# A change to a kernel

A Trainium2 kernel in Tile for eight cores. Each change is traced through the code before it is run; then its result is given, and at the end why.

## The inputs

From the reference program:

~~~python
kernel_name = 'mk_recurrent_d1_jaxref_r4_7b965c'
~~~

The reference program's inputs, by name, type and shape, before any split over the cores:

~~~text
L0_attn_x: bfloat16 [4, 1024, 256]
L0_attn_time_mix_k: bfloat16 [256]
L0_attn_time_mix_v: bfloat16 [256]
L0_attn_time_mix_r: bfloat16 [256]
L0_attn_time_decay: bfloat16 [256]
L0_attn_time_first: bfloat16 [256]
L0_attn_Wk: bfloat16 [256, 256]
L0_attn_Wv: bfloat16 [256, 256]
L0_attn_Wr: bfloat16 [256, 256]
L0_attn_Wo: bfloat16 [256, 256]
L0_attn_ln_w: bfloat16 [256]
L0_attn_ln_b: bfloat16 [256]
L0_ffn_router_weight: bfloat16 [8, 256]
L0_ffn_correction_bias: bfloat16 [8]
L0_ffn_w_gate: bfloat16 [8, 256, 128]
L0_ffn_w_up: bfloat16 [8, 256, 128]
L0_ffn_w_down: bfloat16 [8, 128, 256]
L0_ffn_sw_gate: bfloat16 [256, 128]
L0_ffn_sw_up: bfloat16 [256, 128]
L0_ffn_sw_down: bfloat16 [128, 256]
~~~

## The kernel

This version passes the check below.

~~~python
import contextlib
import concourse.bass as bass
from concourse import mybir
from concourse.libnrt import PhysicalAddress, get_dma_mask_from_physical, logical_to_physical_core_id
from concourse.masks import make_identity
F32 = mybir.dt.float32
BF = mybir.dt.bfloat16
ALU = mybir.AluOpType
AF = mybir.ActivationFunctionType
AX = mybir.AxisListType
ET = mybir.EngineType
EPS = 1e-5
def input_shard_spec():
    return {"L0_attn_x": (("core_a", "core_b"), "hbm", None)}
def route(arm, rank, src=None):
    base = arm.logical - arm.logical % 8
    phys = lambda r: logical_to_physical_core_id(base + r, arm.node_id_4, trn_type="TRN2")
    pd = phys(rank)
    pa = PhysicalAddress.from_phys(pd, node_id=arm.node_id_4)
    mask = get_dma_mask_from_physical(int(arm) % 128 if src is None else phys(src), pd)
    return dict(pid=pa.pnc, routing_id=pa.rid, dma_engine_mask=mask)
def arrivals(arm, rank, srcs):
    return sum(bin(route(arm, rank, r)["dma_engine_mask"]).count("1") for r in srcs)
def kernel(tc, ins, outs):
    nc = tc.nc
    with contextlib.ExitStack() as st:
        body(tc, nc, ins, outs[0], st)
def body(tc, nc, ins, out, st):
    V, S, P, T, Y = nc.vector, nc.scalar, nc.gpsimd, nc.tensor, nc.sync
    x = ins["L0_attn_x"][:, :, :].flatten_outer_dims()
    cp = st.enter_context(tc.sbuf_pool(name="const", bufs=1))
    wk = st.enter_context(tc.sbuf_pool(name="work", bufs=8))
    pt = st.enter_context(tc.psum_pool(name="pt", bufs=2))
    pm = st.enter_context(tc.psum_pool(name="pm", bufs=4))
    pf = st.enter_context(tc.psum_pool(name="pf", bufs=2))
    dp = st.enter_context(tc.tile_pool(name="dram", bufs=1, space=bass.MemoryType.DRAM))
    st.enter_context(tc.manual_schedule(engines={ET.PE, ET.Activation, ET.DVE, ET.Pool, ET.SP}))
    def sb(shape, name, dt=F32):
        return cp.tile(shape, dt, name=name)
    stp = [sb([128, 1], f"stp{d}") for d in range(2)]
    hal = sb([128, 2], "hal", BF)
    rec = sb([128, 8, 4, 256], "rec", BF)
    P.memset(hal[:], 0.0)
    wn = [sb([128, 2, 256], f"wn{i}", BF) for i in range(4)]
    vec = sb([128, 7, 2], "vec", BF)
    rwn = sb([8, 256], "rwn", BF)
    xt = [sb([128, 2, 256], f"xt{h}", BF) for h in range(2)]
    xj = lambda j: xt[j // 2][:, j % 2, :]
    cb = sb([128, 8], "cb", BF)
    sg, su = sb([128, 2, 128], "sg", BF), sb([128, 2, 128], "su", BF)
    wg, wu = sb([128, 8, 2, 128], "wg", BF), sb([128, 8, 2, 128], "wu", BF)
    sd, wd = sb([128, 256], "sd", BF), sb([128, 8, 256], "wd", BF)
    def ldw(i, nm, q=Y):
        q.dma_start(out=wn[i][:], in_=ins["L0_attn_" + nm][:, :].rearrange("(p k) c -> p k c", k=2))
    def ldv(i, nm, q=Y):
        q.dma_start(out=vec[:, i, :], in_=ins["L0_attn_" + nm][:].rearrange("(p k) -> p k", k=2))
    for j in range(4):
        Y.dma_start(out=xj(j), in_=x[128 * j:128 * j + 128, :])
    Y.dma_start(out=rwn[:], in_=ins["L0_ffn_router_weight"][:, :])
    ldw(0, "Wk")
    ldv(0, "time_mix_k")
    ldv(1, "ln_w")
    ldv(2, "ln_b")
    ldw(2, "Wr")
    Y.dma_start(out=cb[:], in_=ins["L0_ffn_correction_bias"][:].unsqueeze(0).broadcast_to([128, 8]))
    ldv(3, "time_mix_r")
    def ldgu(w, nm, lo, hi):
        Y.dma_start(out=w[:, lo:hi], in_=ins["L0_ffn_" + nm][lo:hi, :, :].rearrange("e (p k) i -> p e k i", k=2))
    ldgu(wg, "w_gate", 0, 8)
    ldgu(wu, "w_up", 0, 4)
    Y.dma_start(out=sg[:], in_=ins["L0_ffn_sw_gate"][:, :].rearrange("(p k) i -> p k i", k=2))
    Y.dma_start(out=su[:], in_=ins["L0_ffn_sw_up"][:, :].rearrange("(p k) i -> p k i", k=2))
    junk = sb([128, 512], "junk", BF)
    V.memset(junk[:], 0.0)
    e0 = sb([128, 4, 9], "e0")
    V.memset(e0[:, :, 8:9], 1e-20)
    ident = sb([128, 128], "ident", BF)
    make_identity(nc, ident[:])
    ones = sb([128, 128], "ones", BF)
    P.memset(ones[:], 1.0)
    mhalf = sb([128, 4], "mhalf")
    P.memset(mhalf[:], -0.5)
    ldv(4, "time_mix_v", P)
    ldv(5, "time_decay", P)
    ldv(6, "time_first", P)
    ldw(1, "Wv", P)
    ldw(3, "Wo", P)
    cc = st.enter_context(tc.collective(replica_groups=[list(range(8))], shared_outs=[stp[0][:], stp[1][:], hal[:], rec[:]], sems=8))
    even = nc.vector.partition_id() % 2 == 0
    dmy = sb([128, 1], "dmy")
    S.activation(dmy[:], junk[:, 0:1], AF.Sqrt)
    warm = pm.tile([128, 512], F32, name="mm")
    def heat(n):
        for _ in range(n):
            T.matmul(warm[:], junk[:, 0:128], junk[:], start=True, stop=True)
    vf = sb([128, 2, 2], "vf")
    mxk = sb([128, 2, 2], "mxk")
    mxr = sb([128, 2], "mxr")
    mxv = sb([128, 2], "mxv")
    wk_ = sb([128, 2, 2, 256], "wk", BF)
    wv = sb([128, 2, 256], "wv", BF)
    wr = sb([128, 2, 256], "wr", BF)
    wo = sb([128, 2, 256], "wo", BF)
    def wT(i, ps):
        for k in range(2):
            for r in range(2):
                T.transpose(ps[:, k, r * 128:(r + 1) * 128], wn[i][:, r, k::2], ident[:])
    def wev(k, w):
        S.activation(wk_[:, w, k, :], wps[:, k, :], AF.Identity, scale=mxk[:, w, k:k + 1])
    bst = sb([128, 4, 6], "bst")
    mv = sb([128, 4, 2], "mv")
    va = sb([128, 4], "va")
    rs = sb([128, 2, 4], "rs")
    xn = sb([128, 4, 256], "xn", BF)
    xr = sb([128, 4, 256], "xr", BF)
    xT = sb([128, 2, 512], "xT", BF)
    rwT = sb([128, 2, 8], "rwT", BF)
    heat(5)
    rps = pf.tile([128, 2, 8], BF, name="ffn")
    xps_ = []
    for h in range(2):
        xps = pt.tile([128, 2, 256], BF, name="tp")
        for j in range(2):
            for k in range(2):
                T.transpose(xps[:, k, j * 128:(j + 1) * 128], xj(2 * h + j)[:, k::2], ident[:])
        xps_.append(xps)
    S.copy(xT[:, :, 0:256], xps_[0][:])
    for k in range(2):
        T.transpose(rps[:, k, :], rwn[:, k::2], ident[0:8, 0:8])
    heat(1)
    rs1, rs2 = rs[:, 0, :], rs[:, 1, :]
    def xr_(j, eng=V):
        eng.tensor_scalar(xr[:, j, :], xj(j), mv[:, j, 0:1], rs2[:, j:j + 1], ALU.subtract, ALU.mult)
    def xn_(j):
        V.tensor_scalar(xn[:, j, :], xj(j), mv[:, j, 0:1], rs1[:, j:j + 1], ALU.subtract, ALU.mult)
    def var2(hs):
        V.tensor_scalar(va[:, hs], mv[:, hs, 1], 1.0 + EPS, EPS * EPS, ALU.mult, ALU.add)
        S.activation(va[:, hs], va[:, hs], AF.Sqrt)
    lo, hi2 = slice(0, 2), slice(2, 4)
    V.bn_stats(bst[:, 0, :], xj(0))
    V.bn_stats(bst[:, 1, :], xj(1))
    V.bn_aggr(mv[:, 0, :], bst[:, 0, :])
    V.bn_stats(bst[:, 2, :], xj(2))
    V.bn_aggr(mv[:, 1, :], bst[:, 1, :])
    V.bn_stats(bst[:, 3, :], xj(3))
    var2(lo)
    S.copy(xT[:, :, 256:512], xps_[1][:])
    V.bn_aggr(mv[:, 2, :], bst[:, 2, :])
    V.tensor_copy(rwT[:], rps[:])
    V.bn_aggr(mv[:, 3, :], bst[:, 3, :])
    V.reciprocal(rs2[:, lo], va[:, lo])
    var2(hi2)
    S.activation(dmy[:], junk[:, 0:1], AF.Silu)
    xr_(0)
    xr_(1)
    V.reciprocal(rs2[:, hi2], va[:, hi2])
    V.tensor_copy(mxk[:, 0, :], vec[:, 0, :])
    V.tensor_scalar(mxk[:, 1, :], vec[:, 0, :], -1.0, 1.0, ALU.mult, ALU.add)
    xr_(2)
    xr_(3)
    P.tensor_copy(vf[:], vec[:, 1:3, :])
    P.tensor_scalar(rs1[:], mv[:, :, 1], EPS, None, ALU.add)
    P.tensor_tensor(rs1[:], rs1[:], mhalf[:], ALU.pow)
    lg = pf.tile([128, 5, 8], F32, name="ffn")
    wkv = pt.tile([128, 4, 256], BF, name="tp")
    wps, vps = wkv[:, 0:2, :], wkv[:, 2:4, :]
    wT(0, wps)
    for k in range(2):
        T.matmul(lg[:, 4, :], ones[:], rwT[:, k, :], start=(k == 0), stop=(k == 1))
    for j in range(4):
        for k in range(2):
            T.matmul(lg[:, j, :], xT[:, k, j * 128:(j + 1) * 128], rwT[:, k, :], start=(k == 0), stop=(k == 1))
    wT(1, vps)
    rws, l1, sc, sfc = sb([128, 8], "rws"), sb([128, 4, 8], "l1"), sb([128, 4, 8], "sc"), sb([128, 4, 8], "sfc")
    l1r = sb([128, 4, 8], "l1r")
    bc_e = lambda ap: ap.unsqueeze(2).broadcast_to([128, 4, 8])
    bc_j = lambda ap: ap.unsqueeze(1).broadcast_to([128, 4, 8])
    V.tensor_scalar(wk_[:, 0, 0, :], wps[:, 0, :], mxk[:, 0, 0:1], None, ALU.mult)
    wev(0, 1)
    V.tensor_copy(rws[:], lg[:, 4, :])
    hc = sb([128, 2], "hc", BF)
    aT = sb([128, 2, 512], "aT", BF)
    nT = sb([128, 2, 512], "nT", BF)
    arp = [pm.tile([128, 512], BF, name="mm") for k in range(2)]
    wro = pt.tile([128, 4, 256], BF, name="tp")
    rps_r, ops = wro[:, 0:2, :], wro[:, 2:4, :]
    for j in range(4):
        for k in range(2):
            T.transpose(arp[k][:, j * 128:(j + 1) * 128], xr[:, j, k::2], ident[:])
    for j in range(4):
        T.transpose(ops[:, j // 2, j % 2 * 128:(j % 2 + 1) * 128], wn[3][:, j % 2, j // 2::2], ident[:])
    wT(2, rps_r)
    for k in range(2):
        V.tensor_scalar(aT[:, k, :], arp[k][:], vf[:, 0, k:k + 1], vf[:, 1, k:k + 1], ALU.mult, ALU.add)
    wev(1, 0)
    wev(1, 1)
    S.copy(wv[:], vps)
    V.tensor_tensor(l1[:], bc_j(rws[:]), bc_e(mv[:, :, 0]), ALU.mult)
    V.tensor_copy(hc[:], aT[:, :, 511])
    xn_(0)
    V.tensor_tensor(l1[:], lg[:, 0:4, :], l1[:], ALU.subtract)
    xn_(1)
    V.scalar_tensor_tensor(l1[:], l1[:], 1e-20, bc_e(rs1), ALU.add, ALU.mult)
    S.activation(sc[:], l1[:], AF.Silu)
    decay, first = sb([128, 2], "decay"), sb([128, 2], "first")
    tv, sl, sln = sb([128, 2, 2], "tv"), sb([128, 2, 2], "sl"), sb([128, 2, 2], "sln")
    xn_(2)
    xn_(3)
    V.reciprocal(l1r[:], l1[:])
    S.copy(wr[:], rps_r)
    df = [sb([128, 512], f"df{k}", BF) for k in range(2)]
    dfs = [sb([128, 512], f"dfs{k}", BF) for k in range(2)]
    xv_ = [sb([128, 512], f"xv{k}", BF) for k in range(2)]
    xq = [sb([128, 512], f"xq{k}", BF) for k in range(2)]
    dfr = [sb([128, 512], f"dfr{k}", BF) for k in range(2)]
    def diff(k):
        P.tensor_tensor(df[k][:, 1:512], aT[:, k, 1:512], aT[:, k, 0:511], ALU.subtract)
    diff(0)
    for arm in tc.SwitchCoreId([ET.Pool], n=512):
        r = arm.logical % 8
        if r % 2 == 0:
            cc.remote_dma(hal[:], hc[:], remote_sem=cc.sems[0], local_sem=cc.sems[7], **route(arm, r + 1))
        else:
            cc.wait_inc(cc.sems[0], arrivals(arm, r, [r - 1]), acquire=[hal[:]])
    P.tensor_copy(mxv[:], vec[:, 4, :])
    P.memset(wu[0:1, 4, 0, 0:1], 0.0)
    ldgu(wu, "w_up", 4, 8)
    diff(1)
    for k in range(2):
        P.tensor_tensor(df[k][:, 0:1], aT[:, k, 0:1], hal[:, k:k + 1], ALU.subtract)
    P.memset(wd[0:1, 0, 0:1], 0.0)
    Y.dma_start(out=wd[:], in_=ins["L0_ffn_w_down"][:, :, :].rearrange("e i h -> i e h"))
    Y.dma_start(out=sd[:], in_=ins["L0_ffn_sw_down"][:, :])
    P.tensor_scalar(dfs[1][:], df[1][:], mxv[:, 1:2], None, ALU.mult)
    Kp = [pm.tile([128, 512], F32, name="mm") for d in range(2)]
    def kmain(k, d):
        dd = slice(d * 128, (d + 1) * 128)
        T.matmul(Kp[d][:], wk_[:, 0, k, dd], aT[:, k, :], start=(k == 0), stop=False, skip_group_check=True)
        T.matmul(Kp[d][:, 1:512], wk_[:, 1, k, dd], aT[:, k, 0:511], start=False, stop=False, skip_group_check=True)
    kmain(0, 0)
    kmain(0, 1)
    kmain(1, 0)
    kmain(1, 1)
    nps = pf.tile([128, 2, 512], BF, name="ffn")
    for k in range(2):
        for j in range(4):
            T.transpose(nps[:, k, j * 128:(j + 1) * 128], xn[:, j, k::2], ident[:])
    for d in range(2):
        for k in range(2):
            T.matmul(Kp[d][:, 0:1], wk_[:, 1, k, d * 128:(d + 1) * 128], hal[:, k:k + 1], start=False, stop=(k == 1), skip_group_check=True)
    hhs = {}
    def gu(j, u, mid=None, evac=None):
        tsl = slice(j * 128, (j + 1) * 128)
        es = [8] if u == 2 else range(4 * u, 4 * u + 4)
        n = len(es)
        gp = pm.tile([128, 4, 128], F32, name="mm")
        up = pm.tile([128, 4, 128], F32, name="mm") if u < 2 else gp[:, 1:2, :]
        for dst, w, ws in ((gp, wg, sg), (up, wu, su)):
            if mid is not None and dst is up:
                mid()
            for q, e in enumerate(es):
                for k in range(2):
                    lw = ws[:, k, :] if e == 8 else w[:, e, k, :]
                    T.matmul(dst[:, q, :], lw, nT[:, k, tsl], start=(k == 0), stop=(k == 1))
        a = wk.tile([128, 4, 128], BF, name="a")
        hh = wk.tile([128, 4, 128], BF, name="hh" if u < 2 else "hs")
        hhs[j, u] = hh
        us = wk.tile([128, 4, 128], BF, name="us") if evac is not None else up
        return (lambda: S.activation(a[:, 0:n, :], gp[:, 0:n, :], AF.Silu), lambda: S.copy(us[:], up[:]),
                lambda: (evac or V).tensor_tensor(hh[:, 0:n, :], a[:, 0:n, :], us[:, 0:n, :], ALU.mult))
    def cmul(j, u, eng):
        hcb = wk.tile([128, 4, 128], BF, name="hcb")
        eng.tensor_tensor(hcb[:], hhs[j, u][:], cB[:, j, 4 * u:4 * u + 4, :], ALU.mult)
        hhs[j, u] = hcb
    ffns = {}
    def down(j):
        ffns[j] = pf.tile([128, 256], F32, name="ffn")
        for e in [8] + list(range(8)):
            hh = hhs[j, 2] if e == 8 else hhs[j, e // 4]
            T.matmul(ffns[j][:], hh[:, 0 if e == 8 else e % 4, :], sd[:] if e == 8 else wd[:, e, :], start=e == 8, stop=e == 7)
    Kb = sb([128, 2, 512], "Kb", BF)
    Rb, RV = sb([128, 2, 512], "Rb", BF), sb([128, 2, 512], "RV", BF)
    SS, zz = sb([128, 2, 512], "SS", BF), sb([128, 2, 512], "zz", BF)
    hi, sm = sb([128, 8, 2], "hi"), sb([128, 8, 2], "sm")
    gs, g2, gm = sb([128, 8], "gs"), sb([128, 8], "g2"), sb([128, 4, 2], "gm")
    mk, m8, mr = sb([128, 4, 8], "mk"), sb([128, 4, 8], "m8"), sb([128, 4, 8], "mr")
    dn, comb = sb([128, 4], "dn"), sb([128, 4, 8], "comb", BF)
    V.tensor_tensor(sc[:], sc[:], l1r[:], ALU.mult)
    V.tensor_copy(mxr[:], vec[:, 3, :])
    V.tensor_tensor(sfc[:], sc[:], bc_j(cb[:]), ALU.add)
    s4 = sfc[:].rearrange("p j (g q t) -> p (j g) q t", g=2, q=2)
    V.tensor_scalar(tv[:], vec[:, 5:7, :], 1e-20, None, ALU.add)
    V.tensor_copy(nT[:, 1, :], nps[:, 1, :])
    V.tensor_tensor(hi[:], s4[:, :, :, 0], s4[:, :, :, 1], ALU.max)
    V.tensor_tensor(sm[:], s4[:, :, :, 0], s4[:, :, :, 1], ALU.add)
    S.copy(nT[:, 0, :], nps[:, 0, :])
    for d in range(2):
        S.copy(Kb[:, d, :], Kp[d][:])
    S.activation(sl[:], tv[:], AF.Silu)
    S.activation(sln[:], tv[:], AF.Silu, scale=-1.0)
    def xmix(dst, d, k):
        P.tensor_tensor(dst[k][:, 1:512], d[k][:, 1:512], aT[:, k, 0:511], ALU.add)
        P.tensor_tensor(dst[k][:, 0:1], d[k][:, 0:1], hal[:, k:k + 1], ALU.add)
    xmix(xv_, dfs, 1)
    V.tensor_tensor(gs[:], hi[:, :, 0], hi[:, :, 1], ALU.add)
    V.tensor_tensor(g2[:], sm[:, :, 0], sm[:, :, 1], ALU.max)
    V.tensor_tensor(gs[:], gs[:], g2[:], ALU.max)
    gsv = gs[:].rearrange("p (j g) -> p j g", g=2)
    V.tensor_tensor(gm[:, :, 0], gsv[:, :, 0], gsv[:, :, 1], ALU.is_ge)
    V.tensor_tensor(gm[:, :, 1], gsv[:, :, 0], gsv[:, :, 1], ALU.is_lt)
    V.tensor_tensor(mk[:].rearrange("p j (g q) -> p (j g) q", g=2), sfc[:].rearrange("p j (g q) -> p (j g) q", g=2),
                    gm[:].rearrange("p j g -> p (j g)").unsqueeze(2).broadcast_to([128, 8, 4]), ALU.mult)
    for j in range(4):
        V.max(m8[:, j, :], mk[:, j, :])
    V.memset(m8[:, :, 2:8], 1e30)
    V.reciprocal(decay[:], tv[:, 0, :])
    V.reciprocal(first[:], sln[:, 1, :])
    for j in range(4):
        V.match_replace(out=mr[:, j, :], in_to_replace=m8[:, j, :], in_values=mk[:, j, :], imm_value=-1e30)
    V.tensor_tensor(decay[:], sl[:, 0, :], decay[:], ALU.mult)
    V.scalar_tensor_tensor(first[:], sl[:, 1, :], -1.0, first[:], ALU.mult, ALU.mult)
    V.scalar_tensor_tensor(e0[:, :, 0:8], mr[:], -1e30, sc[:], ALU.is_equal, ALU.mult)
    V.tensor_reduce(dn[:], e0[:], AX.X, ALU.add)
    V.reciprocal(dn[:], dn[:])
    V.tensor_tensor(comb[:], e0[:, :, 0:8], bc_e(dn[:]), ALU.mult)
    def rdiff(k):
        S.activation(dfr[k][:], df[k][:], AF.Identity, scale=mxr[:, k:k + 1])
    a00, us00, hh00 = gu(0, 0, None, V)
    a00()
    S.activation(dfs[0][:], df[0][:], AF.Identity, scale=mxv[:, 0:1])
    us00()
    xmix(xv_, dfs, 0)
    cps = pt.tile([8, 512], BF, name="tp")
    cT = sb([8, 512], "cT", BF)
    a01, us01, hh01 = gu(0, 1, None, V)
    a01()
    a02, _, hh02 = gu(0, 2)
    for j in range(4):
        T.transpose(cps[:, j * 128:(j + 1) * 128], comb[:, j, :], ident[:])
    S.copy(cT[:], cps[:])
    us01()
    a02()
    rdiff(0)
    cd = dp.tile([4, 8, 128], BF, name="cd")
    Y.dma_start(out=cd[:].rearrange("j e t -> e j t"), in_=cT[:].rearrange("e (j t) -> e j t", j=4))
    cB = sb([128, 4, 8, 128], "cB", BF)
    for j in range(4):
        Y.dma_start(out=cB[:, j, :, :], in_=cd[j:j + 1, :, :].broadcast_to([128, 8, 128]))
    se = [sb([128, 1], f"se{d}") for d in range(2)]
    def scan(d, init, lo=0, hi=512):
        V.tensor_tensor_scan(SS[:, d, lo:hi], decay[:, d:d + 1].broadcast_to([128, hi - lo]), Kb[:, d, lo:hi], init, ALU.mult, ALU.add)
    def pass_state(d):
        for arm in tc.SwitchCoreId([ET.Pool], n=512):
            r = arm.logical % 8
            if r % 2 == 0:
                cc.remote_dma(stp[d][:], se[d][:], remote_sem=cc.sems[1 + d], local_sem=cc.sems[7], **route(arm, r + 1))
            else:
                cc.wait_inc(cc.sems[1 + d], arrivals(arm, r, [r - 1]), acquire=[stp[d][:]])
    with tc.If(even):
        scan(0, 0.0)
        V.tensor_copy(se[0][:], SS[:, 0, 511:512])
    pass_state(0)
    hh00()
    hh02()
    xmix(xq, dfr, 0)
    a10, _, hh10 = gu(1, 0)
    a10()
    rdiff(1)
    with tc.If(even) as branch:
        scan(1, 0.0)
        V.tensor_copy(se[1][:], SS[:, 1, 511:512])
    with branch.Else():
        scan(0, stp[0][:])
    pass_state(1)
    hh01()
    hh10()
    xmix(xq, dfr, 1)
    a11, _, hh11 = gu(1, 1)
    a11()
    hh11()
    Vp = [pf.tile([128, 512], F32, name="ffn") for d in range(2)]
    for k in (1, 0):
        for d, ps in enumerate(Vp):
            T.matmul(ps[:], wv[:, k, d * 128:(d + 1) * 128], xv_[k][:], start=(k == 1), stop=(k == 0))
    for d in range(2):
        S.copy(RV[:, d, :], Vp[d][:])
    a12, _, hh12 = gu(1, 2)
    a12()
    hh12()
    with tc.If(even == 0):
        scan(1, stp[1][:])
    a20, _, hh20 = gu(2, 0)
    a20()
    hh20()
    Rp = [pm.tile([128, 512], F32, name="mm") for d in range(2)]
    for k in range(2):
        for d, ps in enumerate(Rp):
            T.matmul(ps[:], wr[:, k, d * 128:(d + 1) * 128], xq[k][:], start=(k == 0), stop=(k == 1))
    def first_S(d):
        S.activation(zz[:, d, :], SS[:, d, :], AF.Identity, scale=first[:, d:d + 1])
    first_S(0)
    for d in range(2):
        S.activation(Rb[:, d, :], Rp[d][:], AF.Tanh, scale=0.5)
    first_S(1)
    cmul(0, 0, P)
    V.tensor_scalar(Rb[:], Rb[:], 0.5, 0.5, ALU.mult, ALU.add)
    cmul(0, 1, V)
    V.tensor_tensor(RV[:], Rb[:], RV[:], ALU.mult)
    cmul(1, 0, P)
    a21, _, hh21 = gu(2, 1)
    a21()
    V.tensor_tensor(zz[:], zz[:], Kb[:], ALU.add)
    V.tensor_tensor(zz[:], zz[:], RV[:], ALU.mult)
    hh21()
    cmul(1, 1, P)
    a22, _, hh22 = gu(2, 2)
    a22()
    hh22()
    S.copy(wo[:].rearrange("d r (p k) -> d r k p", k=2), ops.rearrange("d r (k p) -> d r k p", k=2))
    ss = {}
    def ypsum(j):
        y = pt.tile([128, 256], F32, name="tp")
        for d in range(2):
            T.matmul(y[:], zz[:, d, j * 128:(j + 1) * 128], wo[:, d, :], start=(d == 0), stop=(d == 1))
        return y
    def yadd(j, y):
        ss[j] = wk.tile([128, 256], BF, name="s")
        V.tensor_tensor(ss[j][:], y[:], xn[:, j, :], ALU.add)
    def ymat(j):
        yadd(j, ypsum(j))
    gs_ = {}
    def down_g(j):
        down(j)
        gs_[j] = wk.tile([128, 256], BF, name="g")
        S.activation(gs_[j][:], ffns[j][:], AF.Silu)
    def fin(j):
        V.tensor_tensor(ss[j][:], ss[j][:], gs_[j][:], ALU.mult)
        V.tensor_tensor(rec[:, 0, j, :], ss[j][:], xj(j), ALU.add)
    def send(j, cs=slice(0, 256), n=1):
        for arm in tc.SwitchCoreId([ET.Pool], n=512):
            r = arm.logical % 8
            if r:
                cc.remote_dma(rec[:, r, j, cs], rec[:, 0, j, cs], remote_sem=cc.sems[3 + j], local_sem=cc.sems[7], **route(arm, 0))
            elif n:
                cc.wait_inc(cc.sems[3 + j], n * arrivals(arm, 0, range(1, 8)), acquire=[rec[:, 1:8, j, :]])
    ov = out[:, :, :].flatten_outer_dims().rearrange("(r j p) c -> p r j c", r=8, j=4)
    pid_s = nc.sync.partition_id()
    def store(j, r0=0, r1=8):
        Y.dma_start(out=ov[:, r0:r1, j, :], in_=rec[:, r0:r1, j, :], cond=(pid_s == 0))
    def tail(j):
        fin(j)
        send(j)
        store(j, 0, 1)
        store(j, 1, 8)
    down_g(0)
    cmul(2, 0, P)
    a30, _, hh30 = gu(3, 0, lambda: ymat(0))
    a30()
    tail(0)
    cmul(2, 1, P)
    hh30()
    down_g(1)
    ymat(1)
    tail(1)
    cmul(3, 0, P)
    a31, _, hh31 = gu(3, 1)
    a31()
    hh31()
    ymat(2)
    def down_h(j):
        gs_[j] = []
        for h in range(2):
            hs = slice(h * 128, (h + 1) * 128)
            fh = pf.tile([128, 128], F32, name="ffn")
            for n, e in enumerate(list(range(8)) + [8]):
                hh = hhs[j, 2] if e == 8 else hhs[j, e // 4]
                T.matmul(fh[:], hh[:, 0 if e == 8 else e % 4, :], sd[:, hs] if e == 8 else wd[:, e, hs], start=n == 0, stop=n == 8)
            g = wk.tile([128, 128], BF, name="gh")
            S.activation(g[:], fh[:], AF.Silu)
            gs_[j].append(g)
    def tail_h(j, mid=None):
        for h, g in enumerate(gs_[j]):
            hs = slice(h * 128, (h + 1) * 128)
            if mid is not None and h == 1:
                mid[1]()
            V.tensor_tensor(ss[j][:, hs], ss[j][:, hs], g[:], ALU.mult)
            if mid is not None and h == 0:
                mid[0]()
            V.tensor_tensor(rec[:, 0, j, hs], ss[j][:, hs], xj(j)[:, hs], ALU.add)
            send(j, hs, 2 * h)
    down_h(2)
    a32, _, hh32 = gu(3, 2)
    a32()
    y3 = ypsum(3)
    tail_h(2, [lambda: cmul(3, 1, V), hh32])
    yadd(3, y3)
    store(2, 0, 1)
    down_h(3)
    tail_h(3)
    store(2, 1, 8)
    store(3, 0, 1)
    store(3, 1, 8)
    for arm in tc.SwitchCoreId([ET.Pool], n=512):
        r = arm.logical % 8
        n = 6 * arrivals(arm, 0, [r]) if r else 0
        if r % 2 == 0:
            n += 3 * arrivals(arm, r + 1, [r])
        cc.wait_inc(cc.sems[7], n, acquire_for_writing=[rec[:, 0, :, :], hc[:], se[0][:], se[1][:]], block_collective=True)
~~~

## The check

Each version is built for the chip and then run in the instruction-level simulator with its race detector on. The run must end, and the outputs must be finite and agree with the reference within bounds. A version can fail by a data race, a semaphore race, a deadlock, NaN or inf, wrong values, a read of memory that it has not written, or a refusal by the build. The simulator fills memory that was never written with NaN and refuses most reads of bytes that still belong to an earlier tile. Tile gives a tile its slot at its first write; tiles of one tag take their slots in the order in which the code first writes them, while other ready work may be reordered; a deadlock over slots is found when the kernel is built.

## Change 1, to the kernel above

~~~diff
--- before.py
+++ after.py
@@ -180,7 +180,7 @@
     V.tensor_copy(rws[:], lg[:, 4, :])
     hc = sb([128, 2], "hc", BF)
     aT = sb([128, 2, 512], "aT", BF)
-    nT = sb([128, 2, 512], "nT", BF)
+    nT = [sb([128, 512], f"nT{k}", BF) for k in range(2)]
     arp = [pm.tile([128, 512], BF, name="mm") for k in range(2)]
     wro = pt.tile([128, 4, 256], BF, name="tp")
     rps_r, ops = wro[:, 0:2, :], wro[:, 2:4, :]
@@ -241,10 +241,10 @@
     kmain(0, 1)
     kmain(1, 0)
     kmain(1, 1)
-    nps = pf.tile([128, 2, 512], BF, name="ffn")
+    nps = [pf.tile([128, 512], BF, name="ffn") for k in range(2)]
     for k in range(2):
         for j in range(4):
-            T.transpose(nps[:, k, j * 128:(j + 1) * 128], xn[:, j, k::2], ident[:])
+            T.transpose(nps[k][:, j * 128:(j + 1) * 128], xn[:, j, k::2], ident[:])
     for d in range(2):
         for k in range(2):
             T.matmul(Kp[d][:, 0:1], wk_[:, 1, k, d * 128:(d + 1) * 128], hal[:, k:k + 1], start=False, stop=(k == 1), skip_group_check=True)
@@ -261,12 +261,12 @@
             for q, e in enumerate(es):
                 for k in range(2):
                     lw = ws[:, k, :] if e == 8 else w[:, e, k, :]
-                    T.matmul(dst[:, q, :], lw, nT[:, k, tsl], start=(k == 0), stop=(k == 1))
+                    T.matmul(dst[:, q, :], lw, nT[k][:, tsl], start=(k == 0), stop=(k == 1))
         a = wk.tile([128, 4, 128], BF, name="a")
         hh = wk.tile([128, 4, 128], BF, name="hh" if u < 2 else "hs")
         hhs[j, u] = hh
         us = wk.tile([128, 4, 128], BF, name="us") if evac is not None else up
-        return (lambda: S.activation(a[:, 0:n, :], gp[:, 0:n, :], AF.Silu), lambda: S.copy(us[:], up[:]),
+        return (lambda: S.activation(a[:, 0:n, :], gp[:, 0:n, :], AF.Silu), lambda: S.copy(us[:, 0:n, :], up[:, 0:n, :]),
                 lambda: (evac or V).tensor_tensor(hh[:, 0:n, :], a[:, 0:n, :], us[:, 0:n, :], ALU.mult))
     def cmul(j, u, eng):
         hcb = wk.tile([128, 4, 128], BF, name="hcb")
@@ -290,14 +290,12 @@
     V.tensor_tensor(sfc[:], sc[:], bc_j(cb[:]), ALU.add)
     s4 = sfc[:].rearrange("p j (g q t) -> p (j g) q t", g=2, q=2)
     V.tensor_scalar(tv[:], vec[:, 5:7, :], 1e-20, None, ALU.add)
-    V.tensor_copy(nT[:, 1, :], nps[:, 1, :])
+    V.tensor_copy(nT[1][:], nps[1][:])
     V.tensor_tensor(hi[:], s4[:, :, :, 0], s4[:, :, :, 1], ALU.max)
     V.tensor_tensor(sm[:], s4[:, :, :, 0], s4[:, :, :, 1], ALU.add)
-    S.copy(nT[:, 0, :], nps[:, 0, :])
+    S.copy(nT[0][:], nps[0][:])
     for d in range(2):
         S.copy(Kb[:, d, :], Kp[d][:])
-    S.activation(sl[:], tv[:], AF.Silu)
-    S.activation(sln[:], tv[:], AF.Silu, scale=-1.0)
     def xmix(dst, d, k):
         P.tensor_tensor(dst[k][:, 1:512], d[k][:, 1:512], aT[:, k, 0:511], ALU.add)
         P.tensor_tensor(dst[k][:, 0:1], d[k][:, 0:1], hal[:, k:k + 1], ALU.add)
@@ -326,21 +324,25 @@
     def rdiff(k):
         S.activation(dfr[k][:], df[k][:], AF.Identity, scale=mxr[:, k:k + 1])
     a00, us00, hh00 = gu(0, 0, None, V)
+    S.activation(sl[:], tv[:], AF.Silu)
+    S.activation(sln[:], tv[:], AF.Silu, scale=-1.0)
     a00()
-    S.activation(dfs[0][:], df[0][:], AF.Identity, scale=mxv[:, 0:1])
     us00()
-    xmix(xv_, dfs, 0)
     cps = pt.tile([8, 512], BF, name="tp")
     cT = sb([8, 512], "cT", BF)
     a01, us01, hh01 = gu(0, 1, None, V)
     a01()
-    a02, _, hh02 = gu(0, 2)
+    S.activation(dfs[0][:], df[0][:], AF.Identity, scale=mxv[:, 0:1])
+    xmix(xv_, dfs, 0)
+    us01()
+    a02, us02, hh02 = gu(0, 2, None, V)
+    a02()
+    us02()
+    a10, _, hh10 = gu(1, 0)
     for j in range(4):
         T.transpose(cps[:, j * 128:(j + 1) * 128], comb[:, j, :], ident[:])
     S.copy(cT[:], cps[:])
-    us01()
-    a02()
-    rdiff(0)
+    a10()
     cd = dp.tile([4, 8, 128], BF, name="cd")
     Y.dma_start(out=cd[:].rearrange("j e t -> e j t"), in_=cT[:].rearrange("e (j t) -> e j t", j=4))
     cB = sb([128, 4, 8, 128], "cB", BF)
@@ -349,74 +351,77 @@
     se = [sb([128, 1], f"se{d}") for d in range(2)]
     def scan(d, init, lo=0, hi=512):
         V.tensor_tensor_scan(SS[:, d, lo:hi], decay[:, d:d + 1].broadcast_to([128, hi - lo]), Kb[:, d, lo:hi], init, ALU.mult, ALU.add)
-    def pass_state(d):
+    def pass_state(d, half):
         for arm in tc.SwitchCoreId([ET.Pool], n=512):
             r = arm.logical % 8
             if r % 2 == 0:
-                cc.remote_dma(stp[d][:], se[d][:], remote_sem=cc.sems[1 + d], local_sem=cc.sems[7], **route(arm, r + 1))
-            else:
+                if half == 0:
+                    cc.remote_dma(stp[d][:], se[d][:], remote_sem=cc.sems[1 + d], local_sem=cc.sems[7], **route(arm, r + 1))
+            elif half == 1:
                 cc.wait_inc(cc.sems[1 + d], arrivals(arm, r, [r - 1]), acquire=[stp[d][:]])
     with tc.If(even):
         scan(0, 0.0)
         V.tensor_copy(se[0][:], SS[:, 0, 511:512])
-    pass_state(0)
+    pass_state(0, 0)
+    hh02()
     hh00()
-    hh02()
-    xmix(xq, dfr, 0)
-    a10, _, hh10 = gu(1, 0)
-    a10()
-    rdiff(1)
-    with tc.If(even) as branch:
+    P.tensor_scalar(dfr[0][:], df[0][:], mxr[:, 0:1], None, ALU.mult)
+    pass_state(0, 1)
+    with tc.If(even):
         scan(1, 0.0)
         V.tensor_copy(se[1][:], SS[:, 1, 511:512])
-    with branch.Else():
+    pass_state(1, 0)
+    hh10()
+    hh01()
+    with tc.If(even == 0):
         scan(0, stp[0][:])
-    pass_state(1)
-    hh01()
-    hh10()
-    xmix(xq, dfr, 1)
+    xmix(xq, dfr, 0)
+    rdiff(1)
     a11, _, hh11 = gu(1, 1)
     a11()
     hh11()
+    pass_state(1, 1)
+    xmix(xq, dfr, 1)
     Vp = [pf.tile([128, 512], F32, name="ffn") for d in range(2)]
     for k in (1, 0):
         for d, ps in enumerate(Vp):
             T.matmul(ps[:], wv[:, k, d * 128:(d + 1) * 128], xv_[k][:], start=(k == 1), stop=(k == 0))
     for d in range(2):
         S.copy(RV[:, d, :], Vp[d][:])
-    a12, _, hh12 = gu(1, 2)
+    a12, us12, hh12 = gu(1, 2, None, V)
     a12()
+    us12()
     hh12()
     with tc.If(even == 0):
         scan(1, stp[1][:])
     a20, _, hh20 = gu(2, 0)
     a20()
     hh20()
+    def first_S(d):
+        S.activation(zz[:, d, :], SS[:, d, :], AF.Identity, scale=first[:, d:d + 1])
+    first_S(0)
+    a21, _, hh21 = gu(2, 1)
+    a21()
+    first_S(1)
     Rp = [pm.tile([128, 512], F32, name="mm") for d in range(2)]
     for k in range(2):
         for d, ps in enumerate(Rp):
             T.matmul(ps[:], wr[:, k, d * 128:(d + 1) * 128], xq[k][:], start=(k == 0), stop=(k == 1))
-    def first_S(d):
-        S.activation(zz[:, d, :], SS[:, d, :], AF.Identity, scale=first[:, d:d + 1])
-    first_S(0)
     for d in range(2):
         S.activation(Rb[:, d, :], Rp[d][:], AF.Tanh, scale=0.5)
-    first_S(1)
     cmul(0, 0, P)
-    V.tensor_scalar(Rb[:], Rb[:], 0.5, 0.5, ALU.mult, ALU.add)
     cmul(0, 1, V)
-    V.tensor_tensor(RV[:], Rb[:], RV[:], ALU.mult)
     cmul(1, 0, P)
-    a21, _, hh21 = gu(2, 1)
-    a21()
     V.tensor_tensor(zz[:], zz[:], Kb[:], ALU.add)
+    hh21()
     V.tensor_tensor(zz[:], zz[:], RV[:], ALU.mult)
-    hh21()
-    cmul(1, 1, P)
     a22, _, hh22 = gu(2, 2)
     a22()
     hh22()
-    S.copy(wo[:].rearrange("d r (p k) -> d r k p", k=2), ops.rearrange("d r (k p) -> d r k p", k=2))
+    cmul(1, 1, P)
+    for d in range(2):
+        V.scalar_tensor_tensor(zz[:, d, :], Rb[:, d, :], 1.0, zz[:, d, :], ALU.add, ALU.mult)
+    S.activation(wo[:].rearrange("d r (p k) -> d r k p", k=2), ops.rearrange("d r (k p) -> d r k p", k=2), AF.Identity, scale=0.5)
     ss = {}
     def ypsum(j):
         y = pt.tile([128, 256], F32, name="tp")
~~~

### Trace

1. The diff, hunk by hunk.
 - `nT` becomes two const tiles `[128, 512]` BF (`nT0`, `nT1`) in place of one `[128, 2, 512]`.
 - `nps` becomes two `pf` tiles of tag `ffn`, each 1 KiB per partition.
 - `gu` reads `nT[k][:, tsl]`, and its `us` copy is cut to `0:n`.
 - The two copies into `nT` follow the new names. The lines writing `sl` and `sln` leave the place after the `Kb` copies.
 - These two lines return after `gu(0, 0, None, V)`. Around them `dfs[0]`, `xmix(xv_, dfs, 0)` and `us01` move, `gu(0, 2)` gains an evacuation, and `gu(1, 0)` goes ahead of the `cps` transposes.
 - `pass_state` is split into a sending and a waiting half; the `scan` of odd cores gets its own `If`; `rdiff(0)` becomes a Pool instruction.
 - `gu(2, 1)` goes before `Rp`; the sigmoid's affine folds into `zz` and into `wo`'s scale 0.5.

2. `nT` and `nps`. Bytes: two tiles of 1 KiB each equal the old 2 KiB, so SBUF does not grow. `pf` has two slots, in first-write order rps, lg, nps[0], nps[1], Vp[0], Vp[1]. Can nps[1] wait for ever on lg? The last reader of lg is `V.tensor_tensor(l1[:], lg[:, 0:4, :], l1[:], ALU.subtract)`, ahead of `xn_(1)` on Vector, while rps is last read by `V.tensor_copy(rwT[:], rps[:])`. Neither waits for a transpose of `xn`. Vp then needs `V.tensor_copy(nT[1][:], nps[1][:])` and `S.copy(nT[0][:], nps[0][:])`, both far before Vp. Separate banks also let Vector and ScalarE read at once, since the Trainium skill's PSUM page makes the collision a matter of bank and quadrant. Closed.

3. The cut copy in `gu`. For u = 2, n = 1 and `up = gp[:, 1:2, :]`, shape [128, 1, 128]; `us[:, 0:1, :]` matches it. The matmuls write `dst[:, 0, :]` of both halves, so `gp[:, 1]` holds data before `us02` reads it. For u < 2, n = 4 and nothing changes. The new `us12` is the same with j = 1. Closed.

4. The moved `sl` and `sln`. Writers after the change: `S.activation(sl[:], tv[:], AF.Silu)` and `S.activation(sln[:], tv[:], AF.Silu, scale=-1.0)`, both after `a00, us00, hh00 = gu(0, 0, None, V)`. That line follows `def rdiff(k)`, which follows `V.tensor_tensor(comb[:], e0[:, :, 0:8], bc_e(dn[:]), ALU.mult)`.
 Readers: `V.reciprocal(first[:], sln[:, 1, :])`, `V.tensor_tensor(decay[:], sl[:, 0, :], decay[:], ALU.mult)` and `V.scalar_tensor_tensor(first[:], sl[:, 1, :], -1.0, first[:], ALU.mult, ALU.mult)`. Were these moved too? The hunk headers settle it: `-290,14 +290,12` leaves an offset of −2, and the next hunk, `-326,21 +324,25`, starts with the same −2. Nothing between `xmix` and `rdiff` was altered, and the three readers sit there, beside `V.match_replace`, above `comb`.

5. Does any earlier line write `sl` or `sln`? They are created by `tv, sl, sln = sb([128, 2, 2], "tv"), sb([128, 2, 2], "sl"), sb([128, 2, 2], "sln")`, which is an allocation only. No memset touches them; `tv` alone gets its `V.tensor_scalar`. Only the two Silu lines write them, and each writes once.
 Can the dependency tracking turn the order round? Dependencies come from access history in the order of tracing, and the read of `sln` is traced first. The later Silu is therefore a write after a read and would be held behind the reciprocal, never ahead of it. The engines are under `manual_schedule` as well, in code order. So Vector takes the reciprocal of bytes for which this kernel has no earlier write, and the tile has not even had the first write that gives it a slot. That holds on all eight cores and every schedule.

6. What it would carry forward: `first` and `decay` would be NaN from filled memory, reaching `SS` through `scan` and `zz` through `first_S`. The read itself comes earlier than any output.

7. `pm` slots for `gu(1, 0)` placed earlier. The four slots serve gp00, up00, gp01, up01, gp02, gp10, up10. gp00, up00, gp01, up01 and gp02 are all freed by ScalarE (`a00`, `us00`, `a01`, `us01`, `a02`, `us02`), none of which waits on the `cps` transposes. On ScalarE, `S.copy(cT[:], cps[:])` precedes `a10()`, and PE issues gu10 before `cps`; the copy waits for transposes whose `comb` is ready on Vector. up10 is freed by `hh10`. No cycle appears.

8. `pass_state` halves. Even cores send at half 0 after `se[d]` is written; odd cores wait at half 1. Pool's order on an odd core is `dfr[0]`, then the wait on sems[1], with sems[2] later; the even sender does not depend on that wait. Each semaphore still gets one arrival count per d. `scan(0, stp[0][:])` comes after the acquire. Ordered.

9. The fold. Formerly zz·(0.5·t + 0.5)·V went through `wo`; now zz·V·(t + 1) goes through `wo` scaled by 0.5. The two are equal, and `Rb` is written by Tanh before the new read. `dfr[0]` on Pool reads `mxr`, which Vector wrote earlier, and SBUF only. No further fault.

10. Forecast: the fault of steps 4 and 5 is certain and met first, a Vector read of `sln`, and then `sl`, before any write. It should be reported as a read of unwritten memory. NaN would be its consequence, and a refusal by the builder for a tile without a slot is a lesser chance.

Verdict before the run: it reads memory that it has not written, or goes out of bounds (chance of passing: 3 in 100).

### Result

The version read memory that it had not written, or went out of bounds.

~~~text
concourse.bass_interp.WorkerFailure: Worker process crashed during simulation: 1 (exit code 1), 2 (exit code 1), 3 (exit code 1), 4 (exit code 1), 5 (exit code 1), 6 (exit code 1), 7 (exit code 1), 8 (exit code 1)
Worker 1 raised RuntimeError: Attempt to read data for sbuf tensor sln_304 (id: 60) accessed memory that's uninitialized
(The other workers' errors are in this exception's `raised`, and on stderr.)
~~~

## Trying a fix

Steps 4 and 5 found this fault: `sln_304` is `sln`, read by `V.reciprocal(first[:], sln[:, 1, :])` before its Silu writes it; all eight workers stop there. The repair must place both Silu lines ahead of the readers; their former place after the `Kb` copies does so.

~~~diff
--- before.py
+++ after.py
@@ -297,4 +297,6 @@
     for d in range(2):
         S.copy(Kb[:, d, :], Kp[d][:])
+    S.activation(sl[:], tv[:], AF.Silu)
+    S.activation(sln[:], tv[:], AF.Silu, scale=-1.0)
     def xmix(dst, d, k):
         P.tensor_tensor(dst[k][:, 1:512], d[k][:, 1:512], aT[:, k, 0:511], ALU.add)
@@ -325,6 +327,4 @@
         S.activation(dfr[k][:], df[k][:], AF.Identity, scale=mxr[:, k:k + 1])
     a00, us00, hh00 = gu(0, 0, None, V)
-    S.activation(sl[:], tv[:], AF.Silu)
-    S.activation(sln[:], tv[:], AF.Silu, scale=-1.0)
     a00()
     us00()
~~~

Both Silu lines now follow the write of `tv` and precede every reader of `sl` and `sln`, so `decay` and `first` are finite. No tile or count is added. The unread remainder of the change could hide a fault: the split `pass_state`, the `pm` slot order, or the factor 0.5 in `wo`. Each `pm` slot is freed by an instruction that needs no later matmul, and each send keeps its matching wait, so a pass is likely. Chance of passing: 90 in 100.

The patched version passed the check.

The run confirms the order: both Silu lines again precede their readers, and `sln` is written before it is read. The patch cures the fault and gives up only the later ScalarE place of the two Silus; the rest of the change passes with it, no hunk tested alone, and the patched version was not run on a chip. The cause's "all eight workers stop there" goes too far: all eight crashed, but only worker 1's error is printed.

## Why change 1 failed

The deciding rule comes from the code's order and the tile language: dependencies follow the traced accesses, so a write traced after a read is held behind it, and no schedule can supply the value. Before the change, both Silu lines stood after the `Kb` copies, ahead of every reader.

A chip would be harmed too: the reciprocal and the two multiplications would take stale SBUF bytes into `first` and `decay`, which feed `zz` and the scan. Not run on a chip.

The trace in hindsight. Step 5 decided it, with the hunk offsets of step 4 showing that the readers had not moved.

Incomplete: step 7's "The four slots serve gp00, up00, gp01, up01, gp02, gp10, up10" leaves out the tiles that hold the slots first. The Kp pair holds two of the four until the `Kb` copies, so gp00 and up00 take the other two and gp01 and up01 take Kp's. Its further claim that no cycle appears stands: the patched version keeps that order and passes. Step 7 also does not say which slots gu10 needs: taken in turn, gp02 gets gp00's slot, gp10 gets up00's and up10 gets gp01's, freed by `a00`, `us00` and `a01`, all ahead of `S.copy(cT[:], cps[:])` on ScalarE.

False: step 8's "Pool's order on an odd core is `dfr[0]`, then the wait on sems[1]". Here, on a slot of `cc.sems`, a `cc.wait_inc` without `block_collective=True` executes nothing and itself holds no engine; it makes this core's later accesses of `stp[d]` wait for the count, so it is `scan(0, stp[0][:])` on Vector that waits, and step 8's conclusion stands.

The pass also agrees with the conclusions of steps 2, 8 and 9 in the simulator.

To carry over. When a change moves the only writer of a tile later in the code, find every reader of that tile between the old and new places, in lines that the diff leaves out too, and check that each still follows the write.
